# A change to a kernel

A Trainium2 kernel in raw Bass. Each change is traced through the code before it is run; then its result is given, and at the end why.

## The inputs

The reference program's inputs, by name, type and shape:

~~~text
x: float32 [2, 256, 256]
ctx_1024: float32 [2, 4096, 256]
mask_1x1xSxS2_bk1: bool [1, 1, 256, 4096]
L0_xattn_w_q: float32 [256, 256]
L0_xattn_b_q: float32 [256]
L0_xattn_w_k: float32 [256, 256]
L0_xattn_b_k: float32 [256]
L0_xattn_w_v: float32 [256, 256]
L0_xattn_b_v: float32 [256]
L0_xattn_w_o: float32 [256, 256]
L0_xattn_b_o: float32 [256]
L0_attn_Wq: float32 [256, 256]
L0_attn_Wk: float32 [256, 256]
L0_attn_Wv: float32 [512, 256]
L0_attn_Wg: float32 [512, 256]
L0_attn_Wo: float32 [256, 512]
L0_attn_gnorm_w: float32 [128]
L0_ffn_gate_w: float32 [256, 8]
L0_ffn_gate_b: float32 [8]
L0_ffn_expert_w: float32 [8, 256, 256]
L0_ffn_expert_b: float32 [8, 256]
~~~

## The kernel

This version passes the check below. Parts that the changes do not touch are left out, as marked.

~~~python
from contextlib import ExitStack, contextmanager
import numpy as np
import concourse.bass as bass
from concourse import mybir
F32 = mybir.dt.float32
BF16 = mybir.dt.bfloat16
I32 = mybir.dt.int32
U8 = mybir.dt.uint8
U16 = mybir.dt.uint16
ALU = mybir.AluOpType
ACT = mybir.ActivationFunctionType
AXX = mybir.AxisListType.X
AXXY = mybir.AxisListType.XY
P = 128
NB = 2
NQ = 256
D = 256
NKEY = 4096
NBLK = NKEY // P
NH, DK = 16, 16
QT = NQ // P
TT = NB * QT
KIN = D // P
KB = 7
CH = KB * P
HC = CH // 2
G = 4
# ... lines 28 to 30 left out
PADV = 32
# ... lines 32 to 36 left out
K_PART = (0, 1, 2, 0, 1, 0)
Q_PART = (0, 0, 0, 1, 1, 2)
NPROD = len(K_PART)
MROW = NPROD * DK
KROWS = MROW + 3
HF = P // DK
HIDDEN = -1e30
# ... lines 44 to 47 left out
NE = 8
# ... lines 49 to 51 left out
TILES = QT * G
NT = STAGES * TILES
# ... lines 54 to 63 stand in the diff
        st, i = divmod(m, TILES)
        if m < FIRST_TILES:
            out.append(-1)
        elif st == 1:
            out.append((m - FIRST_TILES) // 2)
# ... lines 69 to 72 left out
TILES_AT = {n: [m for m in range(NT) if TILE_STEP[m] == n] for n in range(-1, NU)}
# ... lines 74 to 82 left out
A0, QB, S0, OB, XB = 0, 2, 4, 6, 7
# ... lines 84 to 91 left out
PER = {"k_ready": 8, "k_hi": 4, "k_rest": 4, "k_taken": 4, "k_mid": 4, "k_cut": 4, "v_ready": NVP + 2, "v_evac": NVP + 2,
       "max_ready": NT, "max_read": NT, "diff_ready": STAGES,
       "max_cut": STAGES, "alpha_ready": STAGES, "rows_turned": STAGES, "mrows_ready": STAGES, "score_ready": 2 * NU,
       "prob_ready": 2 * NU, "prob_used": NU, "outT_ready": STAGES, "out_turned": STAGES, "scaled": STAGES,
       "combined": STAGES, "hide_ready": 1, "pad_taken": 1, "masks_loaded": 32, "ctx_loaded0": 16, "ctx_loaded1": 16,
       "mrows_loaded0": 8 * STAGES, "mrows_loaded1": 8 * STAGES,
# ... lines 98 to 107 left out
AT_BANKS = (0, 1, 5, 6)
# ... lines 109 to 112 left out
PAIR_BANKS = (5, 6, 1, 7)
RET_BANKS = (1, 7, 3, 4)
class Chunk:
    def __init__(self, sems, it, loop):
        self.sems, self.it, self.loop = sems, it, loop
        self.ring = GENERAL_RING if loop else RING
        self.ring_at = {what: n for n, what in enumerate(self.ring)}
    def __getitem__(self, name):
# ... lines 121 to 126 stand in the diff
        return S0 if n in (1, 2) and not self.loop else self.pair("k", n)
    def value_bank(self, n):
        return (S0 if self.loop else OB) + n % 2
def build(nc, a):
    with ExitStack() as ctx:
        def sb(name, shape, dt=F32):
            return ctx.enter_context(nc.sbuf_tensor(name, shape, dt))
        def sem(name):
            return ctx.enter_context(nc.semaphore(name))
        ident = sb("ident", [P, P])
# ... lines 137 to 139 left out
        x_in = sb("x_in", [P, TT, D])
        xbo = sb("xbo", [P, TT, D])
        xn = sb("xn", [P, TT, D])
        xnT = sb("xnT", [P, KIN, TT * P])
        wq = sb("wq", [P, KIN, D])
        wk = sb("wk", [P, KIN, D])
# ... lines 146 to 148 left out
        bq4 = sb("bq4", [P, KIN])
        bk = sb("bk", [P, KIN])
# ... lines 151 to 177 left out
        mask_all = sb("mask_all", [P, QT, NKEY], U8)
# ... lines 179 to 181 left out
        ctxT = sb("ctxT", [P, NB, KIN, CH])
# ... lines 183 to 186 left out
        k_full = sb("k_full", [P, 2, CH])
        kpart = sb("kpart", [P, KIN, 3, CH], BF16)
        kstack = sb("kstack", [P, NB, NH, CH], BF16)
        qstack = sb("qstack", [P, NH, NB, NQ], BF16)
        vals = sb("vals", [P, NB, KB, VROW])
        prob = sb("prob", [P, PROBS, 2 * NQ])
# ... lines 193 to 200 left out
        mrows = sb("mrows", [3 * G, 2, NQ], BF16)
        acc = sb("acc", [P, STAGES, TILES, E1])
        rsum = sb("rsum", [P, STAGES, TILES])
        stats = sb("stats", [P, TT, 6])
# ... lines 205 to 212 left out
        nw = sb("nw", [P, 4, QT * RH])
        sumsq = sb("sumsq", [P, TT, RH])
# ... lines 215 to 221 stand in the diff
        sums = w_late[:, 0:half].bitcast(U16)
        sums2 = w_late[:, half:half + half // 2].bitcast(U16)
# ... lines 224 to 245 left out
        squares = late1[:, 5120:6144].rearrange("p (t c) -> p t c", t=2)
        at_tok = late2[:, 0:TT * D].rearrange("p (t c) -> p t c", t=TT)
# ... lines 248 to 263 stand in the diff
            eng.sem_inc(s["settled"], 1)
        @contextmanager
        def each_window(eng, count):
            with eng.Fori(0, NCH) as it:
                with eng.If(it < count):
                    yield Chunk(loop_sems, it, True)
        def loops_done(eng, count):
            eng.wait_ge(s["windows_added"], count + 1)
        def is_fast(eng):
            eng.wait_ge(s["fast_ready"], 1)
# ... lines 274 to 280 stand in the diff
                             ).then_inc(loaded, 16)
# ... lines 282 to 312 stand in the diff
                sp.dma_start(qstack[MROW:KROWS, G * g:G * g + G, b, :], mrows[:, st % 2, :]).then_inc(c[f"mrows_loaded{st % 2}"], 16)
            def late_weights():
                sp.dma_start(w_ret[:, :, :], a["w_ret"].rearrange("(c p) n -> p c n", p=P)).then_inc(s["late_loaded"], 16)
                sp.dma_start(w_reto[:, :, :], a["w_reto"].rearrange("(c p) n -> p c n", p=P)).then_inc(s["late_loaded"], 16)
            def late_constants():
                sp.dma_start(bo_row[:, :], a["bo"].rearrange("(a n) -> a n", a=1).to_broadcast([P, D])).then_inc(s["w_loaded"], 16)
                sp.dma_start(wo[:, :, :], a["wo"].rearrange("(c p) n -> p c n", p=P)).then_inc(s["wo_loaded"], 16)
# ... lines 320 to 325 left out
                sp.dma_start(gb_row[:, :], a["gb"].rearrange("(a n) -> a n", a=1).to_broadcast([P, NE])).then_inc(s["late_loaded"], 16)
            def late_experts():
                sp.dma_start(w_exp[0], a["w_exp"][:, 0:P, :].rearrange("e p n -> p e n")).then_inc(s["late_loaded"], 16)
                sp.dma_start(w_exp[1], a["w_exp"][:, P:2 * P, :].rearrange("e p n -> p e n")).then_inc(s["late_loaded"], 16)
            def write_out():
                for t in range(TT):
                    sp.wait_ge(s["pair_read"], NE * (t + 1))
# ... lines 333 to 346 stand in the diff
                load_rows(only, 1)
                stack_keys(only, 2)
                load_rows(only, 2)
                stack_keys(only, 3)
# ... lines 351 to 357 stand in the diff
                late_experts()
                for st in range(5, STAGES):
                    load_rows(only, st)
                write_out()
            with sp.If(fast < 1):
                sp.dma_start(index[:, :], a["index"]).then_inc(s["index_loaded"], 16)
                sp.wait_ge(s["more_ready"], 2)
# ... lines 365 to 388 left out
        def _(pool):
            for where in (onesb[:, :], ones[:, :], vals[:, :, :, :]):
                pool.memset(where, 1.0).then_inc(s["const_ready"], 1)
            pool.memset(signs[:, 0:1], 1.0)
            pool.memset(signs[:, 1:2], -1.0)
# ... lines 394 to 414 stand in the diff
                    pool.wait_ge(*c.at(f"k_stacked{n - 2}", 96))
# ... lines 416 to 433 stand in the diff
                settle(pool)
                pool.wait_ge(*c.at("masks_loaded", 32))
                settle(pool)
                for kt in range(KB):
                    keys = slice(kt * P, (kt + 1) * P)
                    if kt < W0_OWN:
                        pool.tensor_scalar(hide_q[:, :, keys], mask_q[:, :, keys], HIDDEN, None, ALU.mult)
                        ins = pool.tensor_scalar(hide_k[:, kt, :], mask_k[:, kt, :], HIDDEN, None, ALU.mult)
                    else:
                        pool.tensor_scalar(hide_q[:, :, keys], mask_q[:, :, keys], pad[:, 0:1], HIDDEN, ALU.add, ALU.mult)
                        ins = pool.tensor_scalar(hide_k[:, kt, :], mask_k[:, kt, :], pad[:, 0:1], HIDDEN, ALU.add, ALU.mult)
                ins.then_inc(c["hide_ready"], 1)
# ... lines 446 to 453 stand in the diff
                keys_cut(only, 2)
                keys_cut(only, 3)
                stream_and_bias()
            with pool.If(fast < 1):
                pool.wait_ge(s["more_ready"], 2)
                count = pool.value_load(n_windows[0:1, 0:1], min_val=1, max_val=NCH)
                pool.wait_ge(s["pad_copied"], 1)
# ... lines 461 to 472 left out
        def _(pe):
            def warm_up(count, where):
                for _ in range(count):
# ... lines 476 to 498 stand in the diff
            def take_pair(c, kind, n):
                at = c.ring_at[kind, n]
                if at >= 2:
                    if c.loop:
# ... lines 503 to 528 stand in the diff
                        mm = pe.matmul(out[:, (k - blocks[0]) * D:(k - blocks[0] + 1) * D], ctxT[:, b, i, k * P:(k + 1) * P], wv[:, i, :],
                                       start=(i == 0), stop=(i == KIN - 1))
                mm.then_inc(c["v_ready"], 1)
            def values(c, n):
                if n == 0:
                    pe.wait_ge(s["wv_loaded"], 16)
                if n >= 2:
                    pe.wait_ge(*c.at("v_evac", n - 1))
                value_blocks(c, 0, range(2 * n, min(2 * n + 2, KB)), bank[:, c.value_bank(n), :])
# ... lines 538 to 540 left out
            def max_tile(c, m):
                st, i = divmod(m, TILES)
# ... lines 543 to 555 stand in the diff
                        pe.wait_ge(s["hide_first"], 2)
                pair = take_pair(c, "m", m)
                h = G * g + j
                for half_ in range(2):
                    out = bank[:, pair + half_, 0:HC]
                    hides = c.loop or half_ == 0
                    mm = pe.matmul(out, qstack[0:MROW, h, b, qt * P:(qt + 1) * P], kstack[0:MROW, b, h, half_ * HC:(half_ + 1) * HC],
                                   start=True, stop=not hides, skip_group_check=True)
                    if c.loop:
                        mm = pe.matmul(out, identb[:, :], hide_q[:, qt, half_ * HC:(half_ + 1) * HC], start=False, stop=True, skip_group_check=True)
                    elif half_ == 0:
                        pe.matmul(out[:, 0:P], identb[:, :], hide_q0[:, qt, :], start=False, stop=True, skip_group_check=True)
                mm.then_inc(c["max_ready"], 1)
# ... lines 569 to 575 left out
            def turn_rows(c, st):
                pe.wait_ge(*c.at("max_cut", st + 1))
                take_last_bank(c, "rows", st)
                for qt in range(QT):
                    mm = pe.transpose(xbank_b[0:3 * G, qt * P:(qt + 1) * P],
                                      mpart[:, st % 2, qt, :, :].rearrange("p c h -> p (c h)"), identb[:, :])
                mm.then_inc(c["rows_turned"], 1)
            def turn_outputs(c, st):
                pe.wait_ge(*c.at("outT_ready", st + 1))
                take_last_bank(c, "out", st)
                for qt in range(QT):
                    mm = pe.transpose(bank[:, XB, qt * P:(qt + 1) * P], outT[:, st % 2, qt * P:(qt + 1) * P], ident[:, :])
                mm.then_inc(c["out_turned"], 1)
            def scores(c, u, jj):
                st, kt = divmod(u, KB)
                b, g = divmod(st, NG)
                n = 2 * u + jj
                if n >= 2:
# ... lines 594 to 601 stand in the diff
                    h = G * g + 2 * jj + hh
                    mm = pe.matmul(out[:, hh * NQ:(hh + 1) * NQ], kstack[0:KROWS, b, h, kt * P:(kt + 1) * P], qstack[0:KROWS, h, b, :],
                                   start=(hh == 0 or not hides), stop=not hides, skip_group_check=True)
                if hides:
                    hidden = hide_k[:, kt, :] if c.loop else hide_k0[:, :]
                    mm = pe.matmul(out, identb[:, :], hidden.unsqueeze(1).to_broadcast([P, 2, NQ]),
                                   start=False, stop=True, skip_group_check=True)
                mm.then_inc(c["score_ready"], 1)
            def weighted(c, u):
# ... lines 611 to 615 left out
                for j in range(G):
                    e = (G * g + j) * E1
                    mm = pe.matmul(bank[32 * j:32 * j + PADV, OB, 0:NQ], vals[:, b, kt, e:e + PADV],
# ... lines 619 to 621 left out
            def steps(c):
                pe.wait_ge(s["ones_loaded"], 16)
                for n in range(NU):
                    st, kt = divmod(n, KB)
                    tiles = list(TILES_AT[n])
# ... lines 627 to 686 left out
            def tail_of_all():
# ... lines 688 to 825 left out
                pair(3, 0)
# ... lines 827 to 839 stand in the diff
                for i in range(2 * LATE // ODD_LATE):
                    pe.matmul(bank[0:1, OB, 0:ODD_LATE], signs[:, 0:1], shown[:, i * ODD_LATE:(i + 1) * ODD_LATE],
                              start=(i == 0), stop=(i == 2 * LATE // ODD_LATE - 1), skip_group_check=True)
            def odd_early():
                pe.wait_ge(s["odd_ready"], 2)
                for i in range(EARLY // 2 // ODD_EARLY):
                    pe.matmul(bank[0:1, OB, ODD_LATE:ODD_ALL], signs[:, 1:2], hidden_early[:, i * ODD_EARLY:(i + 1) * ODD_EARLY],
                              start=(i == 0), stop=(i == EARLY // 2 // ODD_EARLY - 1), skip_group_check=True)
# ... lines 848 to 866 stand in the diff
                tail_of_all()
            turns.clear()
            sides.clear()
            with pe.If(fast < 1):
                pe.wait_ge(s["seen_ready"], 1)
                pe.matmul(bank[0:1, XB, 0:NBLK], ones[:, 0:1], flags[:, :], start=True, stop=True).then_inc(s["seen_summed"], 1)
                pe.wait_ge(s["pad_ready"], 1)
# ... lines 874 to 897 left out
        def _(act):
# ... lines 899 to 901 left out
            act.dma_start(mask_q0[:, :, :], a["mask"][:, FIRST * P:(FIRST + 1) * P].rearrange("(t p) k -> p t k", p=P)).then_inc(s["first_masks"], 16)
            act.dma_start(mask_k0[:, :], a["maskT"][FIRST * P:(FIRST + 1) * P, :]).then_inc(s["first_masks"], 16)
            act.wait_ge(s["ident_ready"], 16)
            act.copy(identb[:, :], ident[:, :]).then_inc(s["ident_ready"], 1)
            act.wait_ge(s["bias_loaded"], 32)
            act.mul(bq4[:, :], bq[:, :], DK ** -0.5).then_inc(s["bias_ready"], 1)
            act.wait_ge(s["bias_ready"], 1)
# ... lines 909 to 939 stand in the diff
                    b, blocks, src = 0, range(2 * n, min(2 * n + 2, KB)), bank[:, c.value_bank(n), :]
                else:
                    pair = c.pair("v", n - NVP)
                    b, blocks, src = 1, range(4 * (n - NVP), min(4 * (n - NVP) + 4, KB)), bank[:, pair:pair + 2, :].rearrange("p b k -> p (b k)")
                nk = len(blocks)
                act.copy(vals[:, b, blocks[0]:blocks[0] + nk, 0:NH * E1].rearrange("p k (h e) -> p k h e", e=E1)[:, :, :, 0:DK],
                         src[:, 0:nk * D].rearrange("p (k h d) -> p k h d", k=nk, h=NH)).then_inc(c["v_evac"], 1)
            def rows_out(c, st):
                act.wait_ge(*c.at("rows_turned", st + 1))
                if st >= 2:
                    if c.loop:
                        settle(act)
                    act.wait_ge(*c.at(f"mrows_loaded{st % 2}", 16 * (st // 2)))
                act.copy(mrows[:, st % 2, :], xbank_b[0:3 * G, 0:NQ]).then_inc(c["mrows_ready"], 1)
# ... lines 954 to 959 left out
            def outputs_out(c, st):
# ... lines 961 to 965 left out
                act.copy(outT[:, st % 2, :], bank[:, OB, 0:NQ]).then_inc(c["outT_ready"], 1)
            def exps(c, n):
                u, jj = divmod(n, 2)
                act.wait_ge(*c.at("score_ready", n + 1))
                if jj == 0 and u >= 3:
                    if c.loop:
# ... lines 972 to 978 stand in the diff
                    exps(c, 2 * n)
                    exps(c, 2 * n + 1)
                    if n in LATER and not c.loop:
                        kind, i = LATER[n]
                        (keys_out if kind == "k" else values_out)(c, i if kind == "k" else NVP + i)
# ... lines 984 to 1065 left out
                take_weights(2)
                take_weights(3)
# ... lines 1068 to 1098 stand in the diff
                tail_of_all()
            takes.clear()
            with act.If(fast < 1):
                act.wait_ge(s["pad_spread"], 1)
                act.copy(pads[:, :], bank[:, OB, 0:NCH]).then_inc(s["pad_copied"], 1)
                act.wait_ge(s["more_ready"], 2)
# ... lines 1105 to 1121 left out
        def _(dve):
# ... lines 1123 to 1128 left out
            def pre(ins, wait=True):
                then("dve_pre", ins, wait)
# ... lines 1131 to 1142 left out
            def normalize(which, src, tiles, done, between=(), scale=1.0):
                t0, m = tiles[0], len(tiles)
                for t in tiles:
                    then(which, dve.bn_aggr(moments[:, t, :], stats[:, t, :]), t == tiles[-1])
                if scale == 1.0:
                    then(which, dve.tensor_scalar(nw[:, 0, 0:m], moments[:, t0:t0 + m, 1], EPS, None, ALU.add))
                else:
                    then(which, dve.tensor_scalar(nw[:, 0, 0:m], moments[:, t0:t0 + m, 1], scale ** -2, EPS * scale ** -2, ALU.mult, ALU.add))
                rsqrt(which, nw[:, 0, 0:m], nw[:, 1, 0:m], nw[:, 2, 0:m], nw[:, 3, 0:m], between)
                for t in tiles:
                    dve.tensor_scalar(xn[:, t, :], src[:, t, :], moments[:, t, 0:1], nw[:, 3, t - t0:t - t0 + 1],
                                      ALU.subtract, ALU.mult).then_inc(s[done], 1)
            def layernorms(which, src, tiles, done, between=()):
                for t in tiles:
# ... lines 1157 to 1202 stand in the diff
                pre(dve.memset(mrun[:, :, :], FLOOR_NEG), False)
                pre(dve.memset(wnd[:, :, :], 1.0))
# ... lines 1205 to 1212 left out
                dve.tensor_scalar(flags[:, :], blocks[:, :], ALL_HIDDEN - 0.5, None, ALU.is_lt).then_inc(s["seen_ready"], 1)
# ... lines 1214 to 1225 left out
                dve.tensor_scalar(n_windows[:, :], wnd[:, 11, 0:1], 1.0, None, ALU.max).then_inc(s["more_ready"], 1)
# ... lines 1227 to 1232 left out
                dve.tensor_scalar(chunk_list[:, :], first_of[:, :], 1.0, 0.0, ALU.subtract, ALU.max).then_inc(s["more_ready"], 1)
# ... lines 1234 to 1267 left out
            def combine(c, st):
                src = bank[:, XB, 0:NQ].rearrange("p (i e) -> p i e", e=PADV)[:, :, 0:E1]
                if c.loop:
                    dve.wait_ge(*c.at("scaled", st + 1))
                    settle(dve)
                    dve.wait_ge(*c.at("out_turned", st + 1))
# ... lines 1274 to 1280 stand in the diff
                for n in range(NU):
                    for m in TILES_AT[n]:
# ... lines 1283 to 1468 left out
    mask = np.ascontiguousarray(g["mask_1x1xSxS2_bk1"].reshape(NQ, NKEY))
# ... lines 1470 to 1492 left out
~~~

## The check

Each version is built for the chip and then run in the instruction-level simulator with its race detector on. The run must end, and the outputs must be finite and agree with the reference within bounds. A version can fail by a data race, a semaphore race, a deadlock, NaN or inf, wrong values, a read of memory that it has not written, or a refusal by the build. The simulator fills memory that was never written with NaN and refuses most reads of bytes that still belong to an earlier tile. The race detector takes semaphore waits and drains, with what follows from them, as order. Queue order serves between TensorE's matmuls and transposes, except in the row-tile case below; on another engine it does not order a compute instruction's write after an earlier compute instruction's read, whatever the distance. It also counts as data races, when nothing orders them, two engines on one PSUM bank and 32-partition quadrant, reads included; two matmuls from different row tiles of one tiling mode into one bank and quadrant; and two Pool instructions in which different Q7 cores both read or both write the same 16 partitions, the cores being counted from each operand's start partition. A wait on an engine's compute instruction covers its earlier compute instructions. Most reads of SBUF or PSUM bytes last written under another tensor's name are refused, padding included.

## Change 1, to the kernel above

~~~diff
--- before.py
+++ after.py
@@ -54,10 +54,10 @@
 NU = STAGES * KB
 NVP = 4
 PROBS = 6
-WARM_UP, KEEP_WARM = 34, 3
-ODD_LATE, ODD_EARLY, ODD_AT = 256, 200, 7
+WARM_UP = 14
+ODD_LATE, ODD_EARLY = 256, 200
 ODD_ALL = ODD_LATE + ODD_EARLY
-FIRST_TILES = 10
+FIRST_TILES = 12
 def tile_steps():
     out = []
     for m in range(NT):
@@ -121,6 +121,10 @@
         return self.sems[name]
     def at(self, name, n):
         return self.sems[name], (self.it * PER[name] + n if self.loop else n)
+    def key(self, name, n):
+        if self.loop:
+            return self.at(name, n + 1)
+        return self.at(name, n) if n else (self.sems["first_" + name], 1)
     def pair(self, kind, n):
         return A0 + 2 * (self.ring_at[kind, n] % 2)
     def key_banks(self, n):
@@ -215,7 +219,7 @@
         kpart_room = kpart[:, :, :, :].rearrange("p f c k -> p (f c k)")
         qparts = [room[:, 0:3 * TT * P // 2].bitcast(BF16).rearrange("p (c t) -> p c t", c=3)
                   for room in (xbo[:, :, :].rearrange("p t c -> p (t c)"), acc[:, :, :, :].rearrange("p s i e -> p (s i e)"))]
-        q_rest = prob[:, :, :].rearrange("p a b -> p (a b)")[:, 0:KIN * TT * P].rearrange("p (f t) -> p f t", f=KIN)
+        q_rest = prob[:, :, :].rearrange("p a b -> p (a b)")[:, 0:KIN * TT * P].rearrange("p (n q) -> p n q", n=NB * KIN)
         w_ret = w_late[:, 0:KIN * (2 * D + 2 * NV)].rearrange("p (c n) -> p c n", c=KIN)
         w_reto = w_late[:, KIN * (2 * D + 2 * NV):].rearrange("p (c n) -> p c n", c=NV // P)
         half = NKEY // 4
@@ -248,16 +252,17 @@
         y_tok = late2[:, 1024:1024 + TT * NV].rearrange("p (t c) -> p t c", t=TT)
         bank = ctx.enter_context(nc.psum_tensor("bank", [P, 8, 512], F32))
         xbank_b = bank[:, XB, :].bitcast(BF16)
-        names = """x_loaded index_loaded wk_loaded wq_loaded wv_loaded w_loaded wo_loaded late_loaded const_ready ident_ready ones_loaded
-            bias_loaded first_masks bias_ready xnT_ready xnT_evac q_ready q_hi q_taken q_mid q_cut q_stacked0 q_stacked0b q_stacked1 dve_pre xn_ready
-            ctx_half k_half hide_first early_summed odd_ready odd_summed odd_counted fast_ready seen_ready seen_summed more_ready pad_ready pad_spread pad_copied
+        names = """x_loaded x_second index_loaded wk_loaded wq_loaded wv_loaded w_loaded wo_loaded late_loaded const_ready ident_ready ones_loaded
+            bias_loaded first_masks bias_ready xnT_ready xnT_evac q_ready q0_hi q0_taken q0_mid q0_cut q_taken q_hi q_rested q_mid q_cut dve_pre xn_ready
+            ctx_half k_half k2_half hide_first early_summed odd_ready odd_summed odd_counted fast_ready seen_ready seen_summed more_ready pad_ready pad_spread pad_copied
             xbo_ready at_ready at_half o_ready x1_taken n2_ready n3_ready turned turn_taken
             proj_ready v_taken tanh_ready rope_read rope_ready gated_ready att_ready att_done ret_ready
             sq_ready y_ready side_ready side_taken neg_max exp_ready w_ready pair_ready pair_read
             dve_post out_written settled windows_added""".split()
         s = {n: sem(n) for n in names}
+        q_stacked = [sem(f"q_stacked{n}") for n in range(NB * KIN)]
         mask_loaded = [sem(f"mask_loaded{t}") for t in range(QT)]
-        only = Chunk({n: sem(n) for n in PER}, 0, False)
+        only = Chunk({n: sem(n) for n in [*PER, *("first_k_" + n for n in ("hi", "taken", "mid", "cut"))]}, 0, False)
         loop_sems = {n: sem(f"loop_{n}") for n in PER}
         block = ctx.enter_context(nc.Block())
         def settle(eng):
@@ -274,7 +279,10 @@
             return eng.value_load(all_fast[0:1, 0:1], min_val=0, max_val=1)
         @block.sync
         def _(sp):
-            sp.dma_start(x_in[:, :, :], a["x"].rearrange("(t p) c -> p t c", p=P)).then_inc(s["x_loaded"], 16)
+            def load_x(b, loaded):
+                tiles = slice(QT * b, QT * b + QT)
+                sp.dma_start(x_in[:, tiles, :], a["x"][b * NQ:(b + 1) * NQ, :].rearrange("(t p) c -> p t c", p=P)).then_inc(loaded, 16)
+            load_x(0, s["x_loaded"])
             sp.dma_start(wk[:, :, :], a["wk"].rearrange("(c p) n -> p c n", p=P)).then_inc(s["wk_loaded"], 16)
             def load_ctx(b, keys, loaded):
                 sp.dma_start(ctxT[:, b, :, keys], a["ctxT"][b, :, FIRST * P + keys.start:FIRST * P + keys.stop].rearrange("(f p) k -> p f k", p=P)
@@ -282,31 +290,29 @@
             load_ctx(0, slice(0, HC), s["ctx_half"])
             load_ctx(0, slice(HC, CH), only["ctx_loaded0"])
             sp.dma_start(wq[:, :, :], a["wq"].rearrange("(c p) n -> p c n", p=P)).then_inc(s["wq_loaded"], 16)
+            load_x(1, s["x_second"])
             sp.dma_start(wv[:, :, :], a["wv"].rearrange("(c p) n -> p c n", p=P)).then_inc(s["wv_loaded"], 16)
+            for t in range(QT):
+                sp.dma_start(mask_all[:, t, :], a["mask"][t * P:(t + 1) * P, :]).then_inc(mask_loaded[t], 16)
             sp.wait_ge(s["const_ready"], 1)
             sp.dma_start(kstack[MROW:KROWS, :, :, :].rearrange("r b h k -> r (b h k)").rearrange("r (n k) -> r n k", k=512),
                          onesb[:, :].unsqueeze(1).to_broadcast([3, NB * NH * CH // 512, 512])).then_inc(s["ones_loaded"], 16)
             def stack_keys(c, n, parts=(0, 1, 2)):
                 b, f = divmod(n, KIN)
                 for part in parts:
-                    sp.wait_ge(*c.at(("k_hi", "k_mid", "k_cut")[part], n + 1))
+                    sp.wait_ge(*c.key(("k_hi", "k_mid", "k_cut")[part], n))
                     for i in range(NPROD):
                         if K_PART[i] == part:
                             sp.dma_start(kstack[i:MROW:NPROD, b, f * HF:(f + 1) * HF, :], kpart[:, f, part, :]).then_inc(c[f"k_stacked{n}"], 16)
-            def stack_queries(f, b, parts):
-                for part in parts:
-                    sp.wait_ge(s[("q_hi", "q_mid", "q_cut")[part]], f + 1)
-                    for i in range(NPROD):
-                        if Q_PART[i] == part:
-                            sp.dma_start(qstack[i:MROW:NPROD, f * HF:(f + 1) * HF, b, :], qparts[f][:, part, b * NQ:(b + 1) * NQ]
-                                         ).then_inc(s["q_stacked0b" if b else "q_stacked0"], 16)
-            def stack_second_queries():
-                for part in range(3):
-                    sp.wait_ge(s[("q_hi", "q_mid", "q_cut")[part]], 2)
-                    for i in range(NPROD):
-                        if Q_PART[i] == part:
-                            sp.dma_start(qstack[i:MROW:NPROD, HF:NH, :, :].rearrange("r h b q -> r h (b q)"),
-                                         qparts[1][:, part, :]).then_inc(s["q_stacked1"], 16)
+            def stack_queries(n, ready):
+                b, f = divmod(n, KIN)
+                for part, (name, value) in enumerate(ready):
+                    if name:
+                        sp.wait_ge(s[name], value)
+                        for i in range(NPROD):
+                            if Q_PART[i] == part:
+                                sp.dma_start(qstack[i:MROW:NPROD, f * HF:(f + 1) * HF, b, :], qparts[f][:, part, b * NQ:(b + 1) * NQ]
+                                             ).then_inc(q_stacked[n], 16)
             def load_rows(c, st):
                 b, g = divmod(st, NG)
                 sp.wait_ge(*c.at("mrows_ready", st + 1))
@@ -333,14 +339,12 @@
                     sp.dma_start(a["out"][t * P:(t + 1) * P, :], x_in[:, t, :]).then_inc(s["out_written"], 16)
                 sp.wait_ge(s["out_written"], 16 * TT)
             stack_keys(only, 0)
-            stack_queries(0, 0, (1, 2))
-            for t in range(QT):
-                sp.dma_start(mask_all[:, t, :], a["mask"][t * P:(t + 1) * P, :]).then_inc(mask_loaded[t], 16)
+            stack_queries(0, ((None, 0), ("q0_mid", 1), ("q0_cut", 1)))
             load_ctx(1, slice(0, CH), only["ctx_loaded1"])
-            stack_keys(only, 1, (0, 1))
-            stack_second_queries()
-            stack_queries(0, 1, (0, 1, 2))
-            stack_keys(only, 1, (2,))
+            stack_queries(1, (("q_hi", 1), ("q_mid", 1), ("q_cut", 1)))
+            stack_keys(only, 1)
+            for n in (2, 3):
+                stack_queries(n, (("q_hi", n), ("q_mid", n), ("q_cut", n)))
             fast = is_fast(sp)
             with sp.If(fast > 0):
                 late_weights()
@@ -351,7 +355,7 @@
                 late_constants()
                 load_rows(only, 3)
                 load_rows(only, 4)
-                sp.wait_ge(*only.at("k_taken", 4))
+                sp.wait_ge(*only.key("k_taken", 3))
                 sp.wait_ge(*only.at("v_evac", NVP + 2))
                 sp.wait_ge(*only.at("k_stacked2", 96))
                 sp.wait_ge(*only.at("k_stacked3", 96))
@@ -394,21 +398,14 @@
             pool.memset(minus[:, :], -1.0)
             pool.memset(limit[:, :], 1.0 - NQ * EARLY).then_inc(s["const_ready"], 1)
             pool.wait_ge(s["const_ready"], 4)
-            pool.wait_ge(s["q_taken"], 2)
-            pool.tensor_copy(qparts[1][:, 1, :], q_rest[:, 1, :]).then_inc(s["q_mid"], 1)
-            pool.wait_ge(s["q_mid"], 2)
-            pool.tensor_tensor(qparts[1][:, 2, :], q_rest[:, 1, :], qparts[1][:, 1, :], ALU.subtract).then_inc(s["q_cut"], 1)
             for t in range(QT):
                 pool.wait_ge(mask_loaded[t], 16)
             pool.tensor_copy(shown_late[:, :, :], mask_all[:, :, (FIRST + 1) * P:NKEY]).then_inc(s["odd_ready"], 1)
             pool.tensor_copy(hidden_early[:, :], mask_all[:, 1, EARLY // 2:EARLY]).then_inc(s["odd_ready"], 1)
-            pool.wait_ge(*only.at("k_mid", 2))
-            pool.tensor_tensor(kpart[:, 1, 2, :], k_full[:, 1, :], kpart[:, 1, 1, :], ALU.subtract).then_inc(only["k_cut"], 1)
-            fast = is_fast(pool)
             def keys_cut(c, n):
                 f = n % KIN
                 full = k_full[:, n % 2, :]
-                pool.wait_ge(*c.at("k_taken", n + 1))
+                pool.wait_ge(*c.key("k_taken", n))
                 if c.loop:
                     settle(pool)
                 if n >= 2:
@@ -416,18 +413,34 @@
                     if c.loop:
                         settle(pool)
                 pool.tensor_copy(kpart[:, f, 0, :], full).then_inc(c["k_hi"], 1)
-                pool.wait_ge(*c.at("k_hi", n + 1))
+                pool.wait_ge(*c.key("k_hi", n))
                 if c.loop:
                     settle(pool)
                 pool.tensor_tensor(full, full, kpart[:, f, 0, :], ALU.subtract).then_inc(c["k_rest"], 1)
-                pool.wait_ge(*c.at("k_rest", n + 1 if c.loop else n - 1))
+                pool.wait_ge(*c.key("k_rest", n))
                 if c.loop:
                     settle(pool)
                 pool.tensor_copy(kpart[:, f, 1, :], full).then_inc(c["k_mid"], 1)
-                pool.wait_ge(*c.at("k_mid", n + 1))
+                pool.wait_ge(*c.key("k_mid", n))
                 if c.loop:
                     settle(pool)
                 pool.tensor_tensor(kpart[:, f, 2, :], full, kpart[:, f, 1, :], ALU.subtract).then_inc(c["k_cut"], 1)
+            def queries_cut(n):
+                b, f = divmod(n, KIN)
+                full, part = q_rest[:, n, :], qparts[f][:, :, b * NQ:(b + 1) * NQ]
+                pool.wait_ge(s["q_taken"], n)
+                pool.tensor_copy(part[:, 0, :], full).then_inc(s["q_hi"], 1)
+                pool.wait_ge(s["q_hi"], n)
+                pool.tensor_tensor(full, full, part[:, 0, :], ALU.subtract).then_inc(s["q_rested"], 1)
+                pool.wait_ge(s["q_rested"], n)
+                pool.tensor_copy(part[:, 1, :], full).then_inc(s["q_mid"], 1)
+                pool.wait_ge(s["q_mid"], n)
+                pool.tensor_tensor(part[:, 2, :], full, part[:, 1, :], ALU.subtract).then_inc(s["q_cut"], 1)
+            queries_cut(1)
+            keys_cut(only, 1)
+            queries_cut(2)
+            queries_cut(3)
+            fast = is_fast(pool)
             def hide_all(c):
                 pool.tensor_copy(pad[:, :], pads[:, bass.ds(c.it, 1)]).then_inc(c["pad_taken"], 1)
                 pool.wait_ge(*c.at("pad_taken", 1))
@@ -446,8 +459,9 @@
             def stream_and_bias():
                 pool.wait_ge(s["w_loaded"], 16)
                 pool.wait_ge(s["x_loaded"], 16)
-                pool.wait_ge(s["q_stacked0"], 96)
-                pool.wait_ge(s["q_stacked0b"], 96)
+                pool.wait_ge(s["x_second"], 16)
+                pool.wait_ge(q_stacked[0], 96)
+                pool.wait_ge(q_stacked[2], 96)
                 for t in range(TT):
                     pool.tensor_tensor(xbo[:, t, :], x_in[:, t, :], bo_row[:, :], ALU.add).then_inc(s["xbo_ready"], 1)
             with pool.If(fast > 0):
@@ -476,23 +490,29 @@
                     pe.matmul(bank[:, where, 0:P], ones[:, :], ones[:, :], start=True, stop=True)
             pe.wait_ge(s["const_ready"], 2)
             warm_up(WARM_UP, S0)
-            def turn_first():
-                pe.wait_ge(s["ident_ready"], 16)
-                for t in range(TT):
-                    pe.wait_ge(s["xn_ready"], t + 1)
+            def turn_first(b):
+                if b == 0:
+                    pe.wait_ge(s["ident_ready"], 16)
+                else:
+                    pe.wait_ge(*only.key("k_taken", 1))
+                for t in range(QT):
+                    pe.wait_ge(s["xn_ready"], QT * b + t + 1)
                     for f in range(KIN):
-                        mm = pe.transpose(bank[:, S0 + f, t * P:(t + 1) * P], xn[:, t, f * P:(f + 1) * P], ident[:, :])
+                        mm = pe.transpose(bank[:, S0, f * NQ + t * P:f * NQ + (t + 1) * P], xn[:, QT * b + t, f * P:(f + 1) * P], ident[:, :])
                 mm.then_inc(s["xnT_ready"], 1)
-            def queries():
-                pe.wait_ge(s["wq_loaded"], 16)
-                pe.wait_ge(s["xnT_evac"], KIN)
-                for f in range(KIN):
-                    for i in range(KIN):
-                        mm = pe.matmul(bank[:, QB + f, :], wq[:, i, f * P:(f + 1) * P], xnT[:, i, :], start=(i == 0), stop=(i == KIN - 1))
-                    mm.then_inc(s["q_ready"], 1)
+            def queries(n):
+                b, f = divmod(n, KIN)
+                if n == 0:
+                    pe.wait_ge(s["wq_loaded"], 16)
+                pe.wait_ge(s["xnT_evac"], b + 1)
+                out = bank[:, S0 + 1, f * NQ:(f + 1) * NQ] if b else bank[:, QB + f, 0:NQ]
+                for i in range(KIN):
+                    mm = pe.matmul(out, wq[:, i, f * P:(f + 1) * P], xnT[:, i, b * NQ:(b + 1) * NQ], start=(i == 0), stop=(i == KIN - 1),
+                                   skip_group_check=True)
+                mm.then_inc(s["q_ready"], 1)
             def release(c, kind, n):
                 if kind == "k":
-                    return c.at("k_taken", n + 1)
+                    return c.key("k_taken", n)
                 if kind == "v":
                     return c.at("v_evac", NVP + n + 1)
                 return c.at("max_read", n + 1)
@@ -503,26 +523,23 @@
                         settle(pe)
                     pe.wait_ge(*release(c, *c.ring[at - 2]))
                 return c.pair(kind, n)
+            def keys_half(c, n, h):
+                b, f = divmod(n, KIN)
+                if c.loop:
+                    settle(pe)
+                if n == 0 and h == 0 and not c.loop:
+                    pe.wait_ge(s["ctx_half"], 16)
+                else:
+                    pe.wait_ge(*c.at(f"ctx_loaded{b}", 16))
+                for i in range(KIN):
+                    mm = pe.matmul(bank[:, c.key_banks(n) + h, 0:HC], wk[:, i, f * P:(f + 1) * P], ctxT[:, b, i, h * HC:(h + 1) * HC],
+                                   start=(i == 0), stop=(i == KIN - 1))
+                mm.then_inc(c["k_ready"], 1)
             def keys(c, n):
-                b, f = divmod(n, KIN)
                 if c.loop or n in (0, 3):
                     take_pair(c, "k", n)
-                elif n == 1:
-                    pe.wait_ge(s["xnT_evac"], KIN)
-                else:
-                    pe.wait_ge(*c.at("k_taken", 2))
-                if c.loop:
-                    settle(pe)
-                banks = c.key_banks(n)
                 for h in range(2):
-                    if n == 0 and h == 0 and not c.loop:
-                        pe.wait_ge(s["ctx_half"], 16)
-                    else:
-                        pe.wait_ge(*c.at(f"ctx_loaded{b}", 16))
-                    for i in range(KIN):
-                        mm = pe.matmul(bank[:, banks + h, 0:HC], wk[:, i, f * P:(f + 1) * P], ctxT[:, b, i, h * HC:(h + 1) * HC],
-                                       start=(i == 0), stop=(i == KIN - 1))
-                    mm.then_inc(c["k_ready"], 1)
+                    keys_half(c, n, h)
             def value_blocks(c, b, blocks, out):
                 for k in blocks:
                     for i in range(KIN):
@@ -543,13 +560,14 @@
                 b, g = divmod(st, NG)
                 qt, j = divmod(i, G)
                 if i == 0:
-                    pe.wait_ge(s["q_stacked1" if g >= 2 else "q_stacked0b" if b else "q_stacked0"], 96)
+                    pe.wait_ge(q_stacked[2 * b + g // 2], 96)
                     pe.wait_ge(*c.at(f"k_stacked{2 * b + g // 2}", 96))
                     if c.loop:
                         settle(pe)
                 if m == 0:
                     pe.wait_ge(s["ident_ready"], 16 + 1)
-                    pe.wait_ge(s["q_taken"], KIN)
+                    pe.wait_ge(s["q0_taken"], 1)
+                    pe.wait_ge(s["q_taken"], 1)
                     if c.loop:
                         pe.wait_ge(*c.at("hide_ready", 1))
                     else:
@@ -594,8 +612,10 @@
                     pe.wait_ge(*c.at("prob_ready", n - 1))
                 elif c.loop:
                     pe.wait_ge(*c.at("v_evac", NVP))
+                elif jj == 0:
+                    pe.wait_ge(s["k2_half"], 1)
                 else:
-                    pe.wait_ge(*c.at("k_taken", 3))
+                    pe.wait_ge(*c.key("k_taken", 2))
                 out = bank[:, S0 + jj, :]
                 hides = c.loop or kt == 0
                 for hh in range(2):
@@ -827,13 +847,6 @@
                 biases(3)
                 for pr in range(1, 4):
                     pair(3, pr)
-            pe.wait_ge(s["wk_loaded"], 16)
-            keys(only, 0)
-            turn_first()
-            queries()
-            keys(only, 1)
-            values(only, 0)
-            values(only, 1)
             def odd_late():
                 pe.wait_ge(s["odd_ready"], 1)
                 shown = shown_late.rearrange("p t k -> p (t k)")
@@ -848,19 +861,38 @@
                 pe.wait_ge(s["early_summed"], 2)
                 pe.matmul(bank[0:1, OB, ODD_ALL:ODD_ALL + 2], minus[:, :], early_sums[:, :], start=True, stop=True,
                           skip_group_check=True).then_inc(s["odd_summed"], 1)
-            for m in range(FIRST_TILES):
-                max_tile(only, m)
-                if m < 2:
-                    values(only, m + 2)
-                elif m < ODD_AT:
-                    if m == 2:
-                        pe.wait_ge(*only.at("v_evac", NVP))
-                    warm_up(KEEP_WARM, OB)
-                elif m == ODD_AT:
-                    odd_late()
+            pe.wait_ge(s["wk_loaded"], 16)
+            keys(only, 0)
+            turn_first(0)
+            queries(0)
+            queries(1)
+            keys(only, 1)
+            values(only, 0)
+            values(only, 1)
+            max_tile(only, 0)
+            values(only, 2)
+            max_tile(only, 1)
+            values(only, 3)
+            max_tile(only, 2)
+            turn_first(1)
+            max_tile(only, 3)
+            queries(2)
+            max_tile(only, 4)
+            queries(3)
+            max_tile(only, 5)
+            pe.wait_ge(*only.at("v_evac", NVP))
+            odd_late()
+            max_tile(only, 6)
+            odd_early()
+            max_tile(only, 7)
+            keys_half(only, 2, 0)
             turn_rows(only, 0)
-            odd_early()
-            keys(only, 2)
+            max_tile(only, 8)
+            max_tile(only, 9)
+            pe.wait_ge(s["q_taken"], 3)
+            keys_half(only, 2, 1)
+            max_tile(only, 10)
+            max_tile(only, 11)
             fast = is_fast(pe)
             with pe.If(fast > 0):
                 steps(only)
@@ -909,31 +941,38 @@
             act.wait_ge(s["first_masks"], 32)
             act.activation(hide_q0[:, :, :], mask_q0[:, :, :], ACT.Copy, scale=HIDDEN).then_inc(s["hide_first"], 1)
             act.activation(hide_k0[:, :], mask_k0[:, :], ACT.Copy, scale=HIDDEN).then_inc(s["hide_first"], 1)
-            def turn_out():
-                act.wait_ge(s["xnT_ready"], 1)
-                for f in range(KIN):
-                    act.copy(xnT[:, f, :], bank[:, S0 + f, :]).then_inc(s["xnT_evac"], 1)
-            def queries_high(f):
-                act.wait_ge(s["q_ready"], f + 1)
-                act.activation(qparts[f][:, 0, :], bank[:, QB + f, :], ACT.Identity, bias=bq4[:, f:f + 1]).then_inc(s["q_hi"], 1)
-                if f == 0:
-                    act.wait_ge(s["q_hi"], 1)
-                    for i in range(NPROD):
-                        if Q_PART[i] == 0:
-                            act.dma_start(qstack[i:MROW:NPROD, 0:HF, 0, :], qparts[0][:, 0, 0:NQ]).then_inc(s["q_stacked0"], 16)
-            def keys_out(c, n):
+            def turn_out(b):
+                act.wait_ge(s["xnT_ready"], b + 1)
+                act.copy(xnT[:, :, b * NQ:(b + 1) * NQ], bank[:, S0, :].rearrange("p (f q) -> p f q", f=KIN)).then_inc(s["xnT_evac"], 1)
+            def queries_high():
+                act.wait_ge(s["q_ready"], 1)
+                act.activation(qparts[0][:, 0, 0:NQ], bank[:, QB, 0:NQ], ACT.Identity, bias=bq4[:, 0:1]).then_inc(s["q0_hi"], 1)
+                act.wait_ge(s["q0_hi"], 1)
+                for i in range(NPROD):
+                    if Q_PART[i] == 0:
+                        act.dma_start(qstack[i:MROW:NPROD, 0:HF, 0, :], qparts[0][:, 0, 0:NQ]).then_inc(q_stacked[0], 16)
+            def queries_out(n):
+                b, f = divmod(n, KIN)
+                act.wait_ge(s["q_ready"], n + 1)
+                src = bank[:, S0 + 1, f * NQ:(f + 1) * NQ] if b else bank[:, QB + f, 0:NQ]
+                act.activation(q_rest[:, n, :], src, ACT.Identity, bias=bq4[:, f:f + 1]).then_inc(s["q_taken"], 1)
+            def keys_half_out(c, n, h):
                 f = n % KIN
-                banks = c.key_banks(n)
-                for h in range(2):
-                    act.wait_ge(*c.at("k_ready", 2 * n + h + 1))
+                act.wait_ge(*c.at("k_ready", 2 * n + h + 1))
+                if c.loop:
+                    settle(act)
+                if n >= 2 and h == 0:
+                    act.wait_ge(*c.key("k_cut", n - 2))
                     if c.loop:
                         settle(act)
-                    if n >= 2 and h == 0:
-                        act.wait_ge(*c.at("k_cut", n - 1))
-                        if c.loop:
-                            settle(act)
-                    ins = act.activation(k_full[:, n % 2, h * HC:(h + 1) * HC], bank[:, banks + h, 0:HC], ACT.Identity, bias=bk[:, f:f + 1])
-                ins.then_inc(c["k_taken"], 1)
+                ins = act.activation(k_full[:, n % 2, h * HC:(h + 1) * HC], bank[:, c.key_banks(n) + h, 0:HC], ACT.Identity, bias=bk[:, f:f + 1])
+                if h:
+                    ins.then_inc(c["k_taken"], 1)
+                elif n == 2 and not c.loop:
+                    ins.then_inc(s["k2_half"], 1)
+            def keys_out(c, n):
+                for h in range(2):
+                    keys_half_out(c, n, h)
             def values_out(c, n):
                 act.wait_ge(*c.at("v_ready", n + 1))
                 if n < NVP:
@@ -972,7 +1011,8 @@
                         settle(act)
                     act.wait_ge(*c.at("prob_used", u - 2))
                 if n == 0:
-                    act.wait_ge(s["q_cut"], KIN)
+                    act.wait_ge(s["q0_cut"], 1)
+                    act.wait_ge(s["q_cut"], 3)
                 act.activation(prob[:, n % PROBS, :], bank[:, S0 + jj, :], ACT.Exp).then_inc(c["prob_ready"], 1)
             def steps(c):
                 for n in range(NU):
@@ -1068,31 +1108,29 @@
             for h in range(2):
                 act.wait_ge(*only.at("k_ready", h + 1))
                 act.activation(kpart[:, 0, 0, h * HC:(h + 1) * HC], bank[:, only.key_banks(0) + h, 0:HC], ACT.Identity,
-                               bias=bk[:, 0:1]).then_inc(only["k_hi"] if h else s["k_half"], 1)
-            turn_out()
-            queries_high(0)
-            queries_high(1)
-            act.wait_ge(*only.at("k_ready", 4))
-            act.activation(kpart[:, 1, 0, :].rearrange("p (h k) -> p h k", h=2), bank[:, S0:S0 + 2, 0:HC], ACT.Identity,
-                           bias=bk[:, 1:2]).then_inc(only["k_hi"], 1)
+                               bias=bk[:, 0:1]).then_inc(only["first_k_hi"] if h else s["k_half"], 1)
+            turn_out(0)
+            queries_high()
+            queries_out(1)
+            keys_out(only, 1)
             act.wait_ge(s["const_ready"], 4)
-            values_out(only, 0)
-            values_out(only, 1)
-            act.wait_ge(*only.at("k_taken", 2))
-            act.copy(kpart[:, 1, 1, :], k_full[:, 1, :]).then_inc(only["k_mid"], 1)
-            values_out(only, 2)
-            values_out(only, 3)
+            for n in range(NVP):
+                values_out(only, n)
+            turn_out(1)
+            queries_out(2)
+            queries_out(3)
             for t, n in enumerate((EARLY, EARLY // 2)):
                 act.wait_ge(mask_loaded[t], 16)
                 act.activation(unread[:, t * EARLY:t * EARLY + n], mask_all[:, t, 0:n], ACT.Copy, accum_out=early_sums[:, t:t + 1]).then_inc(s["early_summed"], 1)
-            rows_out(only, 0)
-            act.wait_ge(*only.at("mrows_ready", 1))
-            act.dma_start(qstack[MROW:KROWS, 0:G, 0, :], mrows[:, 0, :]).then_inc(only["mrows_loaded0"], 16)
             act.wait_ge(s["odd_summed"], 1)
             act.activation(odd_row[:, 0:ODD_ALL + 2], bank[0:1, OB, 0:ODD_ALL + 2], ACT.Copy, accum_out=any_odd[:, :]).then_inc(s["odd_counted"], 1)
             act.wait_ge(s["odd_counted"], 1)
             act.activation(all_fast[:, :], any_odd[:, :], ACT.Relu, scale=-1.0, bias=limit[:, :]).then_inc(s["fast_ready"], 1)
-            keys_out(only, 2)
+            keys_half_out(only, 2, 0)
+            rows_out(only, 0)
+            act.wait_ge(*only.at("mrows_ready", 1))
+            act.dma_start(qstack[MROW:KROWS, 0:G, 0, :], mrows[:, 0, :]).then_inc(only["mrows_loaded0"], 16)
+            keys_half_out(only, 2, 1)
             fast = is_fast(act)
             with act.If(fast > 0):
                 steps(only)
@@ -1157,46 +1195,46 @@
                     then(which, dve.bn_stats(stats[:, t, :], src[:, t, :]), t == tiles[-1])
                 normalize(which, src, tiles, done, between)
                 dve.wait_ge(s[done], tiles[-1] + 1)
-            dve.wait_ge(s["x_loaded"], 16)
-            for t in range(TT):
-                pre(dve.bn_stats(stats[:, t, :], x_in[:, t, :]), t == TT - 1)
-            normalize("dve_pre", x_in, range(TT), "xn_ready", scale=DK ** -0.5)
+            def first_layernorm(b):
+                tiles = range(QT * b, QT * b + QT)
+                dve.wait_ge(s["x_second" if b else "x_loaded"], 16)
+                for t in tiles:
+                    pre(dve.bn_stats(stats[:, t, :], x_in[:, t, :]), t == tiles[-1])
+                normalize("dve_pre", x_in, tiles, "xn_ready", scale=DK ** -0.5)
+            first_layernorm(0)
             dve.wait_ge(s["bias_loaded"], 32)
             rest = k_full[:, 0, :]
             for h in range(2):
                 part = slice(h * HC, (h + 1) * HC)
                 if h:
-                    dve.wait_ge(*only.at("k_hi", 1))
+                    dve.wait_ge(*only.key("k_hi", 0))
                 else:
                     dve.wait_ge(s["k_half"], 1)
                 ins = dve.scalar_tensor_tensor(rest[:, part], bank[:, only.key_banks(0) + h, 0:HC], bk[:, 0:1], kpart[:, 0, 0, part], ALU.add, ALU.subtract)
-            ins.then_inc(only["k_taken"], 1)
-            dve.wait_ge(*only.at("k_taken", 1))
-            dve.tensor_copy(kpart[:, 0, 1, :], rest).then_inc(only["k_mid"], 1)
-            dve.wait_ge(*only.at("k_mid", 1))
-            dve.tensor_tensor(kpart[:, 0, 2, :], rest, kpart[:, 0, 1, :], ALU.subtract).then_inc(only["k_cut"], 1)
-            for f in range(KIN):
-                dve.wait_ge(s["q_hi"], f + 1)
-                dve.scalar_tensor_tensor(q_rest[:, f, :], bank[:, QB + f, :], bq4[:, f:f + 1], qparts[f][:, 0, :],
-                                         ALU.add, ALU.subtract).then_inc(s["q_taken"], 1)
-                if f == 0:
-                    dve.wait_ge(s["q_taken"], 1)
-                    dve.tensor_copy(qparts[0][:, 1, :], q_rest[:, 0, :]).then_inc(s["q_mid"], 1)
-                    dve.wait_ge(s["q_mid"], 1)
-                    dve.tensor_tensor(qparts[0][:, 2, :], q_rest[:, 0, :], qparts[0][:, 1, :], ALU.subtract).then_inc(s["q_cut"], 1)
-            dve.wait_ge(*only.at("k_hi", 2))
-            dve.scalar_tensor_tensor(k_full[:, 1, :].rearrange("p (h k) -> p h k", h=2), bank[:, S0:S0 + 2, 0:HC], bk[:, 1:2],
-                                     kpart[:, 1, 0, :].rearrange("p (h k) -> p h k", h=2), ALU.add, ALU.subtract).then_inc(only["k_taken"], 1)
+            ins.then_inc(only["first_k_taken"], 1)
+            dve.wait_ge(*only.key("k_taken", 0))
+            dve.tensor_copy(kpart[:, 0, 1, :], rest).then_inc(only["first_k_mid"], 1)
+            dve.wait_ge(*only.key("k_mid", 0))
+            dve.tensor_tensor(kpart[:, 0, 2, :], rest, kpart[:, 0, 1, :], ALU.subtract).then_inc(only["first_k_cut"], 1)
+            part = qparts[0][:, :, 0:NQ]
+            dve.wait_ge(s["q0_hi"], 1)
+            dve.scalar_tensor_tensor(q_rest[:, 0, :], bank[:, QB, 0:NQ], bq4[:, 0:1], part[:, 0, :], ALU.add, ALU.subtract).then_inc(s["q0_taken"], 1)
+            dve.wait_ge(s["q0_taken"], 1)
+            dve.tensor_copy(part[:, 1, :], q_rest[:, 0, :]).then_inc(s["q0_mid"], 1)
+            dve.wait_ge(s["q0_mid"], 1)
+            dve.tensor_tensor(part[:, 2, :], q_rest[:, 0, :], part[:, 1, :], ALU.subtract).then_inc(s["q0_cut"], 1)
+            first_layernorm(1)
             def start_again():
-                dve.wait_ge(*only.at("k_taken", 3))
-                dve.wait_ge(*only.at("k_cut", 2))
+                dve.wait_ge(*only.key("k_taken", 2))
+                dve.wait_ge(*only.key("k_cut", 1))
+                dve.wait_ge(s["q_cut"], 3)
                 dve.wait_ge(*only.at("v_evac", NVP))
                 dve.wait_ge(*only.at("ctx_loaded1", 16))
                 dve.wait_ge(*only.at("mrows_loaded0", 16))
                 for n in range(KIN):
                     dve.wait_ge(*only.at(f"k_stacked{n}", 96))
-                for name in ("q_stacked0", "q_stacked0b", "q_stacked1"):
-                    dve.wait_ge(s[name], 96)
+                for n in range(NB * KIN):
+                    dve.wait_ge(q_stacked[n], 96)
                 dve.wait_ge(s["ones_loaded"], 16)
                 dve.wait_ge(s["odd_ready"], 2)
                 pre(dve.memset(acc[:, :, :, :], 0.0), False)
@@ -1274,7 +1312,8 @@
                     dve.tensor_tensor(acc[:, st, :, :], acc[:, st, :, :], src, ALU.add).then_inc(c["combined"], 1)
                 else:
                     if st == 0:
-                        dve.wait_ge(s["q_stacked1"], 96)
+                        dve.wait_ge(q_stacked[1], 96)
+                        dve.wait_ge(q_stacked[3], 96)
                     dve.wait_ge(*c.at("out_turned", st + 1))
                     dve.tensor_copy(acc[:, st, :, :], src).then_inc(c["combined"], 1)
             def steps(c):
~~~

### Trace

1. Hunks in order.
- Constants: WARM_UP becomes 14, KEEP_WARM and ODD_AT go, FIRST_TILES becomes 12.
- `Chunk.key` adds `first_k_*` semaphores for key block 0.
- `q_rest` becomes four slices of 256 inside `prob`.
- Semaphores: `x_second`, `q0_*`, `q_rested`, `k2_half` and the list `q_stacked[0..3]`.
- SP loads x in two halves; the mask loads move earlier; `stack_queries(n, ready)` works per batch and feature half.
- Pool: `queries_cut(1..3)` and `keys_cut(only, 1)`.
- PE: `turn_first(b)` in bank S0, `queries(n)` in banks QB+f or S0+1, `keys_half`, and a hand-written order of twelve tiles.
- ACT: `turn_out(b)`, `queries_high`, `queries_out(n)`, `keys_half_out`.
- DVE: `first_layernorm(b)`, with the cutting of query 0 only.

2. Key semaphores. Outside the loop, `key(name, 0)` gives `first_k_*` at 1, and `key(name, n)` gives value n. `k_taken` is incremented by ACT for n=1, 2, 3, so values 1, 2, 3 match. `k_hi`, `k_mid` and `k_cut` come from Pool for n=1, 2, 3, and DVE or ACT serves block 0 on separate names. `k_rest` reaches 1 at n=1, and `key("k_rest", 1)` asks for 1. No semaphore mixes Pool with another engine here.

3. Query semaphores. ACT adds to `q_taken` at n=1, 2, 3. Pool adds one each to `q_hi`, `q_rested`, `q_mid` and `q_cut` per n, and waits for n. SP waits for n as well. For n=0, ACT issues the three part-0 copies (48) and SP issues parts 1 and 2, three copies (48), which makes 96. For n=1..3 there are six copies each, again 96.

4. Is `q_rest` in bounds and free? `prob` holds PROBS*2*NQ = 3072 elements per partition, and four slices use 1024. The first Exp write waits on `q0_cut` 1 and `q_cut` 3, which cover the last readers. `acc` holds `qparts[1]`. Its overwrite in `combine` waits on `q_stacked[1]` and `q_stacked[3]`, and `xbo` waits on `q_stacked[0]` and `q_stacked[2]`. These agree with b, f = divmod(n, 2).

5. Does the second layernorm overwrite `nw` while the first still reads it on DVE? Queue order does not cover that. Between the two calls, however, DVE executes `dve.wait_ge(s["q0_hi"], 1)`. That increment follows `q_ready`, which follows `xnT_evac`, which follows PE's wait for `xn_ready` 2. The first call's reads are finished, so this is ordered through PE and ACT.

6. Bank S0 (4) on PE. `turn_first(0)` writes bank 4, and ACT copies it and raises `xnT_evac` to 1. `queries(0)` waits for that before `keys(only, 1)` writes banks 4 and 5. `turn_first(1)` waits on `k_taken` 1, so ACT has read both halves. `queries(2)` waits on `xnT_evac` 2, which lets `keys_half(only, 2, 0)` write bank 4 later. No engine meets another in bank 4.

7. Banks 2 and 3. `queries(0)` writes bank 2 and `queries(1)` writes bank 3. While ACT reads bank 2 after `q_ready` 1, PE writes bank 3, a different bank. DVE reads bank 2 only after `q0_hi`, hence after ACT. Tile 0 waits on `q0_taken` 1 and `q_taken` 1 before it can take either bank. That is sound.

8. Bank S0+1 (5) for batch 1. The destination is `bank[:, S0 + 1, f * NQ:(f + 1) * NQ] if b`. So `queries(2)` writes columns 0..255 of bank 5, and `queries(3)` writes columns 256..511 of the same bank 5. The PE order is `queries(2)`, `max_tile(only, 4)`, `queries(3)`. `queries(2)` raises `q_ready` to 3.
ACT runs `queries_out(2)`: it waits for `q_ready` n + 1 = 3 and then reads bank 5, columns 0..255, over all partitions. That wait covers `queries(2)` only. Does PE wait for this read before `queries(3)`?

9. The waits of `queries(3)`: n is not 0, so there is no `wq_loaded`. `pe.wait_ge(s["xnT_evac"], b + 1)` asks for 2, which `turn_out(1)` gave before `queries_out(2)` on the ACT queue. That wait therefore precedes the read and says nothing of it.
`max_tile(only, 4)`: i=4 and m=4, so neither the `q_stacked` branch nor the m==0 branch is entered. `take_pair` waits on the release of the entry two earlier in the ring, for a run of tiles `max_read` 3, that is, tile 2's reader. RING itself is left out, as is the code that raises `max_read`. Tile 2 was issued before `queries(2)`, and no printed wait makes its reader depend on `q_taken` 2. A key or value entry in its place would name `k_taken` or `v_evac`, whose printed ACT increments up to there precede `queries_out(2)`.

10. Does some later wait close it? `pe.wait_ge(s["q_taken"], 3)` stands before `keys_half(only, 2, 1)`, after tile 9. It protects bank 5 from the next writer but comes well after `queries(3)`. So the ACT read of bank 5 and the PE write of bank 5 are unordered. The columns are disjoint, but that does not help: the Trainium skill's PSUM page says two engines on one bank and quadrant collide whether or not the columns overlap, and asks for guarding by bank × quadrant. Both accesses cover all four quadrants.

11. Accumulation in bank 5: the `start=True` of `queries(3)` clears bits of the whole bank, but the group of `queries(2)` is already closed by its stop, so its data stays. Values are not the trouble.

12. Remaining PE places. `odd_late` in OB follows `v_evac` NVP, so ACT has finished there, and OB is not read until `odd_summed`. `keys_half(only, 2, 1)` is guarded by `q_taken` 3. `scores` for jj=0 waits `k2_half` and for jj=1 waits `k_taken` 2, one per bank. `turn_rows` after tile 7 has all eight tiles of stage 0 behind it; `take_last_bank` is left out.

13. Deadlock? ACT waits `odd_summed` before `keys_half_out(2, 0)`. PE's `odd_early` stands before `keys_half(only, 2, 0)` and needs `odd_ready` 2 and `early_summed` 2. Pool raises the first before any query wait, and ACT raises the second before waiting. PE's wait for `q_taken` 3 is met by ACT ahead of `odd_summed`. Tile 8 needs `q_stacked[0]`, since 2*0 + 1//2 = 0. No cycle shows.

14. Weighing. Semaphore counts, SBUF reuse and progress all close. The open fault is PE's `queries(3)` writing bank S0+1 with nothing ordering it after ACT's `queries_out(2)` read of that bank. A detector based on waits should report it, even if tile 4 usually leaves time for the read. The only reserve is the left-out `max_read` code, which would have to hide an order from `queries_out(2)` into tile 2's reader. The forecast is a data race through a PSUM bank conflict.

Verdict before the run: it fails with a data race (chance of passing: 10 in 100).

### Result

The version failed with a data race.

~~~text
PsumBankConflict: PSUM bank conflict (core 0): Activation READ(bank) and the earlier PE WRITE(bank) both use PSUM bank 5, partitions 0-31, and nothing orders them: the earlier instruction is PE instruction #67 and engine Activation is only synchronized with PE instructions through #62.
Prior Instruction I-702 :  PE Matmult out=[dt.float32@bank_set+2816:[[4096, 128], [1, 256]]] in=[dt.float32@xnT_set+768:[[1024, 128], [1, 256]], dt.float32@wq_set+384:[[512, 128], [1, 128]]] start_tensor_calc=False stop_tensor_calc=True tile_size=(128, 128) tile_position=(0, 0)  update:S[q_ready]++1
Current Instruction I-4212 : ACT Activation wait:S[q_ready]>=3 out=[dt.float32@prob_set+512:[[3072, 128], [1, 256]]] in=[dt.float32@bank_set+2560:[[4096, 128], [1, 256]], dt.float32@bq4_set:[[2, 128], [1, 1]], 1, 0] func=ActivationFunctionType.Identity  update:S[q_taken]++1
~~~

## Trying a fix

Steps 7 to 10 found it. PE's I-702 writes from 2816, columns 256 to 511 of bank 5: `queries(3)`. Activation's I-4212, `queries_out(2)`, reads from 2560 after `q_ready` 3. PE must wait for `q_taken` 2 before `queries(3)`; the wait for 3 comes too late.

~~~diff
--- before.py
+++ after.py
@@ -879,4 +879,5 @@
             queries(2)
             max_tile(only, 4)
+            pe.wait_ge(s["q_taken"], 2)
             queries(3)
             max_tile(only, 5)
~~~

`queries_out(2)` raises `q_taken` to 2 when its read of bank 5 is over, so `queries(3)` can no longer meet it. ACT needs only `queries(2)` and earlier PE work for that increment, so no cycle arises. The third increment follows the counted two and waits for `queries(3)`, so the count is safe. The other printed bank reuses are guarded; the left-out ring, `take_last_bank` and the rooms behind `shown_late` remain the risk of a hidden second fault. Chance of passing: 82 in 100.

The patched version passed the check.

The patched version passes, though it was not run on a chip. The wait cures the fault: ACT's read of bank 5 ends before `queries(3)` writes there. "PE must wait" is too strong: `queries_out(2)` could instead wait for `q_ready` 4. What is given up is any overlap of `queries(3)`, and of the PE work queued behind it, with that read. Of the steps named above as finding it, step 7 treats only banks 2 and 3; steps 8 to 10 found it. The forecast left the ring, `take_last_bank` and the rooms behind `shown_late` open as left-out code.

## Why change 1 failed

The deciding rule is in the check and in the Trainium skill's PSUM page: two engines must not share a bank and quadrant at once, even at disjoint columns. Before the change, `bank[:, QB + f, :]` gave each query result its own bank, so waiting for `q_ready` `f + 1` was enough to keep each of ACT's reads off PE's query writes. A run on a chip could be harmed where the two accesses overlap in time: the page gives `PSUM_COLLISION`, status 1004 and mostly wrong data in a colliding reader.

The trace in hindsight. The forecast was right, and steps 8 to 10 decided it.

Step 9 rested partly on the left-out RING and `max_read` code. The message settles this doubt, since it finds nothing that orders the pair. Step 12 left `take_last_bank` open. The failing run says nothing about that, but the patched version passes with the same `turn_rows` call.

To carry over. When two results that had a PSUM bank each are packed into column halves of one bank, check that waits, direct or through other engines, order the read of the first half after the write of the second, or that write after the read. Disjoint columns do not separate two engines in one bank and quadrant.
